# A change to a kernel

A Trainium2 kernel in Tile. Each change is traced through the code before it is run; then its result is given, and at the end why.

## The inputs

The reference program's inputs, by name, type and shape:

~~~text
L0_attn_a_x: float32 [2, 2048, 512]
L0_attn_a_W_rvk: float32 [1536, 512]
L0_attn_a_W_out: float32 [512, 512]
L0_attn_a_time_decay: float32 [512]
L0_attn_a_time_first: float32 [512]
L0_attn_b_in_proj_w: float32 [2048, 512]
L0_attn_b_conv_w: float32 [1024, 1, 4]
L0_attn_b_conv_b: float32 [1024]
L0_attn_b_x_proj_w: float32 [160, 1024]
L0_attn_b_dt_proj_w: float32 [1024, 128]
L0_attn_b_dt_proj_b: float32 [1024]
L0_attn_b_A_log: float32 [1024, 16]
L0_attn_b_D_param: float32 [1024]
L0_attn_b_out_proj_w: float32 [512, 1024]
L0_ffn_lut: float32 [16]
L0_ffn_gate_idx: int32 [1376, 512]
L0_ffn_up_idx: int32 [1376, 512]
L0_ffn_down_idx: int32 [512, 1376]
~~~

## The kernel

This version passes the check below.

~~~python
from contextlib import ExitStack
import concourse.bass as bass
import concourse.tile as tile
from concourse import mybir
from concourse.masks import make_identity
from concourse._compat import with_exitstack
F32 = mybir.dt.float32
I32 = mybir.dt.int32
AF = mybir.ActivationFunctionType
ALU = mybir.AluOpType
PSUM = bass.MemoryType.PSUM
DRAM = bass.MemoryType.DRAM
P = 128
NTOK = 4096
SEQ = 2048
C = 512
KC = C // P
FF = 1376
NF = (FF + P - 1) // P
NLUT = 16
DI = 1024
ND = DI // P
NS = 16
RK = 128
KCONV = 4
EPS = 1e-5
TA = 512
TB = 256
SLOTS = 32
NQ = NS // 4
def rows(i):
    return min(P, FF - i * P)
class Line:
    def __init__(self):
        self.items = []
    def at(self, t, fn, *args):
        self.items.append((t, len(self.items), fn, args))
    def emit(self):
        for _, _, fn, args in sorted(self.items, key=lambda item: item[:2]):
            fn(*args)
@with_exitstack
def block_kernel(ctx: ExitStack, tc: tile.TileContext, a: dict, out: bass.AP):
    nc = tc.nc
    V, S, G, PE = nc.vector, nc.scalar, nc.gpsimd, nc.tensor
    const = ctx.enter_context(tc.tile_pool(name="const", bufs=1))
    dram = ctx.enter_context(tc.tile_pool(name="dram", bufs=1, space=DRAM))
    ident = const.tile([P, P], F32, name="ident")
    make_identity(nc, ident)
    mhalf = const.tile([P, 4], F32, name="mhalf")
    G.memset(mhalf, -0.5)
    lut = const.tile([P, NLUT], F32, name="lut")
    nc.sync.dma_start(lut, a["lut"].partition_broadcast(P))
    wff = [dram.tile([P, 3 * C], F32, name=f"wff{i}") for i in range(NF)]
    x1d = [dram.tile([TA, C], F32, name=f"x1d{i}") for i in range(NTOK // TA)]
    def layernorm_T(xt, n, xnT, small, new_xn, trp):
        st = small.tile([P, n, 6], F32, tag="st", name="st")
        mv = small.tile([P, n, 2], F32, tag="mv", name="mv")
        rs = small.tile([P, n, 1], F32, tag="rs", name="rs")
        for j in range(n):
            V.bn_stats(st[:, j, :], xt(j))
            V.bn_aggr(mv[:, j, :], st[:, j, :])
        G.tensor_scalar(rs, mv[:, :, 1:2], EPS, None, ALU.add)
        G.tensor_tensor(rs[:, :, 0], rs[:, :, 0], mhalf[:, :n], ALU.pow)
        for j in range(n):
            xn = new_xn()
            V.tensor_scalar(xn, xt(j), mv[:, j, 0:1], rs[:, j, :], ALU.subtract, ALU.mult)
            tr = trp.tile([P, KC, P], F32, tag="mm", name="tr")
            for k in range(KC):
                PE.transpose(tr[:, k, :], xn[:, k * P : (k + 1) * P], ident)
            S.copy(xnT[:, :, j * P : (j + 1) * P], tr)
    with ExitStack() as pa:
        wpool = pa.enter_context(tc.tile_pool(name="a_w", bufs=1))
        xp = pa.enter_context(tc.tile_pool(name="a_x", bufs=2))
        xnp = pa.enter_context(tc.tile_pool(name="a_xn", bufs=2))
        small = pa.enter_context(tc.tile_pool(name="a_small", bufs=2))
        carp = pa.enter_context(tc.tile_pool(name="a_car", bufs=2))
        wk = pa.enter_context(tc.tile_pool(name="a_wk", bufs=11))
        lp = pa.enter_context(tc.tile_pool(name="a_lut", bufs=1))
        mmp = pa.enter_context(tc.tile_pool(name="a_mm", bufs=5, space=PSUM))
        lkp = pa.enter_context(tc.tile_pool(name="a_lk", bufs=3, space=PSUM))
        wcol = wpool.tile([P, KC], F32, name="wcol")
        ucol = wpool.tile([P, KC], F32, name="ucol")
        nc.sync.dma_start(wcol, a["time_decay"])
        nc.sync.dma_start(ucol, a["time_first"])
        S.activation(wcol, wcol, AF.Exp)
        V.tensor_scalar(wcol, wcol, -1.0, None, ALU.mult)
        wu = wpool.tile([P, KC], F32, name="wu")
        nwu = wpool.tile([P, KC], F32, name="nwu")
        V.tensor_tensor(wu, wcol, ucol, ALU.add)
        V.tensor_scalar(nwu, wu, -1.0, None, ALU.mult)
        wrvk = wpool.tile([P, KC, 3 * C], F32, name="wrvk")
        wout = wpool.tile([P, KC, C], F32, name="wout")
        def load_x(i):
            xt = xp.tile([P, TA // P, C], F32, tag="x", name="x")
            nc.sync.dma_start(
                xt, a["x"][i * TA : (i + 1) * TA, :].rearrange("(j p) c -> p j c", p=P)
            )
            return xt
        first = load_x(0)
        for k in range(KC):
            nc.sync.dma_start(wrvk[:, k, :], a["w_rvk"][k * P : (k + 1) * P, :])
        nc.sync.dma_start(wout, a["w_out"].rearrange("(k p) d -> p k d", p=P))
        poly = wpool.tile([P, NLUT], I32, name="poly")
        V.tensor_copy(poly, lut.bitcast(I32))
        for k in range(4):
            half = poly.rearrange("p (a t b) -> p a t b", t=2, b=1 << k)
            V.tensor_tensor(half[:, :, 1, :], half[:, :, 1, :], half[:, :, 0, :], ALU.bitwise_xor)
        def lookup(i):
            def it(name, bufs=1):
                return lp.tile([P, 3 * C], I32, tag=name, name=name, bufs=bufs)
            ix = it("ix", 2)
            nc.sync.dma_start(ix, a["idx"][i])
            m = [it(f"m{k}") for k in range(4)]
            for k in range(4):
                V.tensor_scalar(m[k], ix, 31 - k, 31, ALU.logical_shift_left,
                                ALU.arith_shift_right)
            m01 = it("m01")
            V.tensor_tensor(m01, m[0], m[1], ALU.bitwise_and)
            def low(to, hi):
                c = [poly[:, 4 * hi + i : 4 * hi + i + 1] for i in range(4)]
                V.tensor_scalar(to, m[0], c[1], c[0], ALU.bitwise_and, ALU.bitwise_xor)
                V.scalar_tensor_tensor(to, m[1], c[2], to, ALU.bitwise_and, ALU.bitwise_xor)
                V.scalar_tensor_tensor(to, m01, c[3], to, ALU.bitwise_and, ALU.bitwise_xor)
            g, t = it("g"), it("t", 2)
            low(t, 3)
            V.tensor_tensor(t, t, m[2], ALU.bitwise_and)
            low(g, 2)
            V.tensor_tensor(t, t, g, ALU.bitwise_xor)
            V.tensor_tensor(t, t, m[3], ALU.bitwise_and)
            low(g, 1)
            V.tensor_tensor(g, g, m[2], ALU.bitwise_and)
            V.tensor_tensor(t, t, g, ALU.bitwise_xor)
            low(g, 0)
            V.tensor_tensor(t, t, g, ALU.bitwise_xor)
            nc.sync.dma_start(wff[i], t.bitcast(F32))
        BF16 = mybir.dt.bfloat16
        rest = wpool.tile([P, NLUT], F32, name="rest")
        wide = wpool.tile([P, NLUT], F32, name="wide")
        V.tensor_copy(rest, lut)
        pieces = wpool.tile([P, 3, NLUT, P], BF16, name="pieces")
        for q in range(3):
            piece = wpool.tile([P, NLUT], BF16, name=f"piece{q}")
            V.tensor_copy(piece, rest)
            V.tensor_copy(wide, piece)
            V.tensor_tensor(rest, rest, wide, ALU.subtract)
            for j in range(NLUT):
                S.activation(pieces[:, q, j, :], ident, AF.Copy, scale=wide[:, j : j + 1])
        def lookup_pe(i):
            ix = lp.tile([P, 3 * C], I32, tag="ix", name="ix", bufs=2)
            nc.sync.dma_start(ix, a["idx"][i])
            ixb = lp.tile([P, 3 * C], BF16, tag="ixb", name="ixb", bufs=1)
            S.copy(ixb, ix)
            w = [lkp.tile([P, C], F32, tag="lk", name="lk") for _ in range(3)]
            for j in range(NLUT):
                one = lp.tile([P, 3 * C], BF16, tag="one", name="one", bufs=3)
                V.tensor_scalar(one, ixb, float(j), None, ALU.is_equal)
                for q in range(3):
                    for b in range(3):
                        PE.matmul(w[b], lhsT=pieces[:, q, j, :], rhs=one[:, b * C : (b + 1) * C],
                                  start=(j == 0 and q == 0), stop=(j == NLUT - 1 and q == 2))
            t = lp.tile([P, 3 * C], I32, tag="t", name="t", bufs=2)
            for b in range(3):
                S.copy(t.bitcast(F32)[:, b * C : (b + 1) * C], w[b])
            nc.sync.dma_start(wff[i], t.bitcast(F32))
        nchunk = NTOK // TA
        car = None
        for ci in range(nchunk):
            xt = first if ci == 0 else load_x(ci)
            xnT = xp.tile([P, KC, TA], F32, tag="xnT", name="xnT")
            layernorm_T(lambda j: xt[:, j, :], TA // P, xnT, small,
                        lambda: xnp.tile([P, C], F32, tag="xn", name="xn"), mmp)
            yT = xp.tile([P, KC, TA], F32, tag="yT", name="yT", bufs=1)
            for c in range(KC):
                def proj(which):
                    ps = mmp.tile([P, TA], F32, tag="mm", name="ps")
                    lo = which * C + c * P
                    for k in range(KC):
                        PE.matmul(ps, lhsT=wrvk[:, k, lo : lo + P], rhs=xnT[:, k, :],
                                  start=(k == 0), stop=(k == KC - 1))
                    return ps
                def t(name):
                    return wk.tile([P, TA], F32, tag="wk", name=name)
                k_ps, r_ps, v_ps = proj(2), proj(0), proj(1)
                w1 = wcol[:, c : c + 1]
                er = t("er")
                S.activation(er, r_ps, AF.Exp, scale=-1.0)
                st3 = wk.tile([P, 3, TA + 1], F32, tag="opq", name="opq", bufs=2)
                o, pp, qq = (st3[:, d, :] for d in range(3))
                if ci % (SEQ // TA) == 0:
                    V.memset(o[:, 0:1], -1e38)
                    V.memset(pp[:, 0:1], 0.0)
                    V.memset(qq[:, 0:1], 0.0)
                else:
                    S.copy(st3[:, :, 0], car[:, :, c])
                if c == 0:
                    nxt = carp.tile([P, 3, KC], F32, tag="car", name="car")
                old, new = slice(0, TA), slice(1, TA + 1)
                V.tensor_tensor_scan(o[:, new], w1.to_broadcast([P, TA]), k_ps, o[:, 0:1],
                                     ALU.add, ALU.max)
                e = t("e")
                V.scalar_tensor_tensor(e, o[:, old], w1, k_ps, ALU.add, ALU.subtract)
                a2, aa = (mmp.tile([P, TA], F32, tag="mm", name=n) for n in ("a2", "aa"))
                b2, bb, aaS = t("b2"), t("bb"), t("aaS")
                S.activation(b2, e, AF.Relu)
                S.activation(b2, b2, AF.Exp, scale=-1.0)
                S.activation(a2, e, AF.Relu, scale=-1.0)
                S.activation(a2, a2, AF.Exp, scale=-1.0)
                S.activation(bb, e, AF.Relu, bias=nwu[:, c : c + 1])
                S.activation(bb, bb, AF.Exp, scale=-1.0)
                S.activation(aaS, e, AF.Relu, bias=wu[:, c : c + 1], scale=-1.0)
                S.activation(aaS, aaS, AF.Exp, scale=-1.0)
                S.copy(aa, aaS)
                bv, vb = t("bv"), t("vb")
                V.tensor_tensor(bv, b2, v_ps, ALU.mult)
                V.tensor_tensor(vb, bb, v_ps, ALU.mult)
                V.tensor_tensor_scan(pp[:, new], a2, bv, pp[:, 0:1], ALU.mult, ALU.add)
                V.tensor_tensor_scan(qq[:, new], a2, b2, qq[:, 0:1], ALU.mult, ALU.add)
                S.copy(nxt[:, :, c], st3[:, :, TA])
                G.tensor_tensor(aaS, aaS, pp[:, old], ALU.mult)
                G.tensor_tensor(vb, aaS, vb, ALU.add)
                V.tensor_tensor(aa, aa, qq[:, old], ALU.mult)
                V.tensor_tensor(aa, aa, bb, ALU.add)
                V.scalar_tensor_tensor(aa, er, 1.0, aa, ALU.add, ALU.mult)
                V.reciprocal(aa, aa)
                V.tensor_tensor(yT[:, c, :], vb, aa, ALU.mult)
            car = nxt
            for j in range(TA // P):
                po = mmp.tile([P, C], F32, tag="mm", name="po")
                for k in range(KC):
                    PE.matmul(po, lhsT=yT[:, k, j * P : (j + 1) * P], rhs=wout[:, k, :],
                              start=(k == 0), stop=(k == KC - 1))
                V.tensor_tensor(xt[:, j, :], xt[:, j, :], po, ALU.add)
            nc.sync.dma_start(x1d[ci].rearrange("(j p) c -> p j c", p=P), xt)
            for i in range(NF * ci // nchunk, NF * (ci + 1) // nchunk):
                (lookup_pe if i % 2 else lookup)(i)
    with ExitStack() as pb:
        wpool = pb.enter_context(tc.tile_pool(name="b_w", bufs=1))
        xp = pb.enter_context(tc.tile_pool(name="b_x", bufs=8))
        wgup = pb.enter_context(tc.tile_pool(name="b_wgu", bufs=4))
        wsp = pb.enter_context(tc.tile_pool(name="b_ws", bufs=8))
        tp = pb.enter_context(tc.tile_pool(name="b_T", bufs=4))
        hp = pb.enter_context(tc.tile_pool(name="b_h", bufs=13))
        up = pb.enter_context(tc.tile_pool(name="b_u", bufs=2))
        dp = pb.enter_context(tc.tile_pool(name="b_d", bufs=2))
        dbp = pb.enter_context(tc.tile_pool(name="b_db", bufs=6))
        bcp = pb.enter_context(tc.tile_pool(name="b_bc", bufs=2))
        sgp = pb.enter_context(tc.tile_pool(name="b_sg", bufs=3))
        wk = pb.enter_context(tc.tile_pool(name="b_wk", bufs=2))
        small = pb.enter_context(tc.tile_pool(name="b_small", bufs=2))
        bcd_p = pb.enter_context(tc.tile_pool(name="b_bcd", bufs=2, space=DRAM))
        mmp = pb.enter_context(tc.tile_pool(name="b_mm", bufs=3, space=PSUM))
        yp = pb.enter_context(tc.tile_pool(name="b_y", bufs=2, space=PSUM))
        dap = pb.enter_context(tc.tile_pool(name="b_dA", bufs=3, space=PSUM))
        cw = wpool.tile([P, ND, KCONV], F32, name="cw")
        cb = wpool.tile([P, ND], F32, name="cb")
        dtb = wpool.tile([P, ND], F32, name="dtb")
        dcol = wpool.tile([P, ND], F32, name="dcol")
        acol = wpool.tile([P, ND, NS], F32, name="acol")
        for tl, nm in ((cw, "conv_w"), (cb, "conv_b"), (dtb, "dt_b"), (dcol, "D"), (acol, "A_log")):
            nc.sync.dma_start(tl, a[nm])
        S.activation(acol, acol, AF.Exp)
        V.tensor_scalar(acol, acol, -1.0, None, ALU.mult)
        diag = wpool.tile([P, ND, P], F32, name="diag")
        for c in range(ND):
            V.tensor_scalar(diag[:, c, :], ident, dcol[:, c : c + 1], None, ALU.mult)
        hst = wpool.tile([P, ND, NS], F32, name="hst")
        cst = wpool.tile([P, ND, KCONV - 1], F32, name="cst")
        wxp = wpool.tile([P, ND, RK + 2 * NS], F32, name="wxp")
        wdt = wpool.tile([P, DI], F32, name="wdt")
        nc.sync.dma_start(wxp, a["x_proj"].rearrange("(k p) d -> p k d", p=P))
        nc.sync.dma_start(wdt, a["dt_proj"])
        nchunk = NTOK // TB
        NJ = TB // P
        line = Line()
        xs = {}
        def mm(name="ps"):
            return mmp.tile([P, 2, TB], F32, tag="mm", name=name)
        def small_w(src):
            w = wsp.tile([P, C], F32, tag="w", name="w")
            nc.sync.dma_start(w, src)
            return w
        def load_x(ci):
            xs[ci] = []
            for j in range(NJ):
                x1 = xp.tile([P, C], F32, tag="x", name="x")
                r = (ci * TB + j * P) % TA
                nc.sync.dma_start(x1, x1d[(ci * TB + j * P) // TA][r : r + P, :])
                xs[ci].append(x1)
        def store_x(ci):
            for j in range(NJ):
                r = ci * TB + j * P
                nc.sync.dma_start(out[r : r + P, :], xs[ci][j])
            del xs[ci]
        def ln(t, ci, box):
            def stats():
                box["xnT"] = tp.tile([P, KC, TB], F32, tag="xnT", name="xnT")
                st = small.tile([P, NJ, 6], F32, tag="st", name="st")
                mv = small.tile([P, NJ, 2], F32, tag="mv", name="mv")
                rs = small.tile([P, NJ, 1], F32, tag="rs", name="rs")
                for j in range(NJ):
                    V.bn_stats(st[:, j, :], xs[ci][j])
                    V.bn_aggr(mv[:, j, :], st[:, j, :])
                G.tensor_scalar(rs, mv[:, :, 1:2], EPS, None, ALU.add)
                G.tensor_tensor(rs[:, :, 0], rs[:, :, 0], mhalf[:, :NJ], ALU.pow)
                box["mv"], box["rs"] = mv, rs
            def scale(j):
                box["xn", j] = wk.tile([P, C], F32, tag="xn", name="xn")
                V.tensor_scalar(box["xn", j], xs[ci][j], box["mv"][:, j, 0:1], box["rs"][:, j, :],
                                ALU.subtract, ALU.mult)
            def turn(j):
                tr = mmp.tile([P, KC, P], F32, tag="mm", name="tr")
                for k in range(KC):
                    PE.transpose(tr[:, k, :], box["xn", j][:, k * P : (k + 1) * P], ident)
                S.copy(box["xnT"][:, :, j * P : (j + 1) * P], tr)
            line.at(t, stats)
            for j in range(NJ):
                line.at(t + 0.7 + 0.1 * j, scale, j)
                line.at(t + 1.0 + 0.1 * j, turn, j)
        def residual(t, dt, ci, n, lhsT, rhs, loads):
            po = []
            def first():
                for j in range(NJ):
                    po.append(mmp.tile([P, C], F32, tag="mm", name="po"))
            def one(i):
                for j in range(NJ):
                    PE.matmul(po[j], lhsT=lhsT(i)[:, j * P : (j + 1) * P], rhs=rhs(i),
                              start=(i == 0), stop=(i == n - 1))
            def add(j):
                V.tensor_tensor(xs[ci][j], xs[ci][j], po[j], ALU.add)
            line.at(t, first)
            for i in range(n):
                line.at(t + dt * i - 4.0, loads, i)
                line.at(t + dt * i + 0.01, one, i)
            for j in range(NJ):
                line.at(t + dt * n + 0.2, add, j)
        def feed_forward(t, dt, td, dtd, ci):
            box, hT, wgu, wd, ps = {}, {}, {}, {}, {}
            ln(t - 1.8, ci, box)
            def load(i):
                wgu[i] = wgup.tile([P, 2, KC, P], F32, tag="wgu", name="wgu")
                nc.sync.dma_start(wgu[i].rearrange("p a k f -> p (a k f)"), wff[i][:, : 2 * C])
            def product(i):
                m = rows(i)
                ps[i] = mm()
                for j in range(2):
                    for k in range(KC):
                        PE.matmul(ps[i][:m, j, :], lhsT=wgu[i][:, j, k, :m], rhs=box["xnT"][:, k, :],
                                  start=(k == 0), stop=(k == KC - 1))
            def gate(i):
                m = rows(i)
                hT[i] = hp.tile([P, TB], F32, tag="hT", name="hT")
                S.activation(hT[i][:m], ps[i][:m, 0, :], AF.Silu)
                V.tensor_tensor(hT[i][:m], hT[i][:m], ps[i][:m, 1, :], ALU.mult)
            def load_d(i):
                wd[i] = small_w(wff[i][:, 2 * C :])
            for i in range(NF):
                ti = t + dt * i
                line.at(ti - 2.5 * max(1.0, dt), load, i)
                line.at(ti, product, i)
                line.at(t + dt * min(i | 1, NF - 1) + 0.75, gate, i)
            residual(td, dtd, ci, NF, lambda i: hT[i][: rows(i)], lambda i: wd[i][: rows(i)], load_d)
        def front(t, ci, box):
            ln(t - 1.8, ci, box)
            wi, xin, ps = {}, {}, {}
            def load(c):
                wi[c] = small_w(a["in_proj"][c])
            def product(cp):
                ps[cp] = mm()
                for j in range(2):
                    w = wi[2 * cp + j].rearrange("p (k f) -> p k f", k=KC)
                    for k in range(KC):
                        PE.matmul(ps[cp][:, j, :], lhsT=w[:, k, :], rhs=box["xnT"][:, k, :],
                                  start=(k == 0), stop=(k == KC - 1))
            def copy(cp):
                two = slice(2 * cp, 2 * cp + 2)
                x = xin[cp] = wk.tile([P, 2, TB + KCONV - 1], F32, tag="xin", name="xin")
                if ci % (SEQ // TB) == 0:
                    G.memset(x[:, :, : KCONV - 1], 0.0)
                else:
                    S.copy(x[:, :, : KCONV - 1], cst[:, two, :])
                S.copy(x[:, :, KCONV - 1 :], ps[cp])
                S.copy(cst[:, two, :], x[:, :, TB:])
                for j in range(2):
                    c = 2 * cp + j
                    S.activation(ps[cp][:, j, :], ps[cp][:, j, :], AF.Identity,
                                 bias=cb[:, c : c + 1], scale=cw[:, c, KCONV - 1 : KCONV])
            def taps(cp, j):
                c = 2 * cp + j
                for i in range(KCONV - 1):
                    V.scalar_tensor_tensor(ps[cp][:, j, :], xin[cp][:, j, i : i + TB],
                                           cw[:, c, i : i + 1], ps[cp][:, j, :], ALU.mult, ALU.add)
            def unit(cp):
                if cp == 0:
                    box["u"] = up.tile([P, ND, TB], F32, tag="u", name="u")
                S.activation(box["u"][:, 2 * cp : 2 * cp + 2, :], ps[cp], AF.Silu)
            for cp in range(ND // 2):
                tc_ = t + 1.6 * cp
                for j in range(2):
                    line.at(tc_ - 4.0 + 0.5 * j, load, 2 * cp + j)
                line.at(tc_, product, cp)
                line.at(tc_ + 0.7, copy, cp)
                for j in range(2):
                    line.at(tc_ + 1.1 + 0.5 * j, taps, cp, j)
                line.at(t + 1.6 * cp + 2.3, unit, cp)
            def x_product():
                p2 = mm()
                for j, (lo, m) in enumerate(((0, RK), (RK, 2 * NS))):
                    for c in range(ND):
                        PE.matmul(p2[:m, j, :], lhsT=wxp[:, c, lo : lo + m], rhs=box["u"][:, c, :],
                                  start=(c == 0), stop=(c == ND - 1))
                bcs = wk.tile([2 * NS, TB], F32, tag="bcs", name="bcs", bufs=1)
                S.copy(bcs, p2[: 2 * NS, 1, :])
                box["dtl"] = wk.tile([P, TB], F32, tag="dtl", name="dtl")
                S.copy(box["dtl"], p2[:, 0, :])
                box["bcd"] = bcd_p.tile([2 * NS, TB], F32, tag="bcd", name="bcd")
                nc.sync.dma_start(box["bcd"], bcs)
            line.at(t + 7.8, x_product)
            step_size(t + 9.5, box, 0)
            step_size(t + SLOTS / 2 + 9.5, box, 1)
        def step_size(t, box, half):
            ps, w1, lt = {}, {}, {}
            def product(q):
                if q == 0:
                    box["dl", half] = dp.tile([P, 4, TB], F32, tag="dl", name="dl")
                    box["du", half] = dp.tile([P, 4, TB], F32, tag="du", name="du")
                dl = box["dl", half]
                ps[q] = mm()
                for j in range(2):
                    c = 4 * half + 2 * q + j
                    PE.matmul(ps[q][:, j, :], lhsT=wdt[:, c * P : (c + 1) * P], rhs=box["dtl"],
                              start=True, stop=True)
                for j in range(2):
                    c = 4 * half + 2 * q + j
                    S.activation(dl[:, 2 * q + j, :], ps[q][:, j, :], AF.Relu, bias=dtb[:, c : c + 1])
                    S.activation(ps[q][:, j, :], ps[q][:, j, :], AF.Abs, bias=dtb[:, c : c + 1])
            def grow(q):
                S.activation(ps[q], ps[q], AF.Exp, scale=-1.0)
                w1[q] = wk.tile([P, 2, TB], F32, tag="w1", name="w1")
                S.activation(w1[q], ps[q], AF.Identity, bias=1.0)
            def log(q):
                lt[q] = wk.tile([P, 2, TB], F32, tag="lt", name="lt")
                S.activation(lt[q], w1[q], AF.Ln)
                V.scalar_tensor_tensor(w1[q], w1[q], 1.0, ps[q], ALU.subtract, ALU.subtract)
            def close(q):
                two = slice(2 * q, 2 * q + 2)
                dl, du = box["dl", half], box["du", half]
                G.tensor_tensor(dl[:, two, :], dl[:, two, :], lt[q], ALU.add)
                G.tensor_tensor(dl[:, two, :], dl[:, two, :], w1[q], ALU.subtract)
                G.tensor_tensor(du[:, two, :], dl[:, two, :],
                                box["u"][:, 4 * half + 2 * q : 4 * half + 2 * q + 2, :], ALU.mult)
            for q in range(2):
                line.at(t + 0.4 * q, product, q)
                line.at(t + 1.2 + 0.1 * q, grow, q)
                line.at(t + 1.8 + 0.1 * q, log, q)
                line.at(t + 2.6 + 0.6 * q, close, q)
        def scan(t, ci, box):
            y, sg, bs, cs, db, wi = {}, {}, {}, {}, {}, {}
            def load(half, q):
                for w, to in ((0, bs), (1, cs)):
                    b = to[half, q] = bcp.tile([P, 4, TB], F32, tag=f"bc{w}", name=f"bc{w}")
                    r = w * NS + 4 * q
                    nc.sync.dma_start(b, box["bcd"][r : r + 4, :].partition_broadcast(P))
            def load_g(c):
                wi[c] = small_w(a["in_proj"][ND + c])
            def gate(cp):
                ps = mm()
                for j in range(2):
                    w = wi[2 * cp + j].rearrange("p (k f) -> p k f", k=KC)
                    for k in range(KC):
                        PE.matmul(ps[:, j, :], lhsT=w[:, k, :], rhs=box["xnT"][:, k, :],
                                  start=(k == 0), stop=(k == KC - 1))
                wi["ps", cp] = ps
            def unit(cp):
                sg[cp] = sgp.tile([P, 2, TB], F32, tag="sg", name="sg")
                S.activation(sg[cp], wi["ps", cp], AF.Silu)
            def start_y(cp):
                y[cp] = yp.tile([P, 2, TB], F32, tag="y", name="y")
                for j in range(2):
                    c = 2 * cp + j
                    PE.matmul(y[cp][:, j, :], lhsT=diag[:, c, :], rhs=box["u"][:, c, :],
                              start=(j == 0), stop=False, skip_group_check=True)
            def grow(half, q, c4):
                d = db[half, q, c4] = dbp.tile([P, 4, TB], F32, tag="db", name="db")
                G.tensor_tensor(d, box["du", half][:, c4, :].unsqueeze(1).to_broadcast([P, 4, TB]),
                                bs[half, q], ALU.mult)
            def decay(half, q, c4, m):
                h = db[half, q, c4, m] = dap.tile([P, 2, TB], F32, tag="dA", name="h")
                for n in range(2):
                    col = 4 * q + 2 * m + n
                    S.activation(h[:, n, :], box["dl", half][:, c4, :], AF.Exp,
                                 scale=acol[:, 4 * half + c4, col : col + 1])
            def run(half, q, c4, m):
                h, d, c = db[half, q, c4, m], db[half, q, c4], 4 * half + c4
                for n in range(2):
                    col = 4 * q + 2 * m + n
                    first = 0.0 if ci % (SEQ // TB) == 0 else hst[:, c, col : col + 1]
                    V.tensor_tensor_scan(h[:, n, :], h[:, n, :], d[:, 2 * m + n, :], first,
                                         ALU.mult, ALU.add)
                two = slice(2 * m, 2 * m + 2)
                V.tensor_tensor(d[:, two, :], h, cs[half, q][:, two, :], ALU.mult)
            def keep(half, q, c4, m):
                h, c, col = db[half, q, c4, m], 4 * half + c4, 4 * q + 2 * m
                S.copy(hst[:, c, col : col + 2], h[:, :, TB - 1])
            def fold(half, q, c4):
                d = db[half, q, c4]
                G.tensor_tensor(d[:, 0:2, :], d[:, 0:2, :], d[:, 2:4, :], ALU.add)
                G.tensor_tensor(d[:, 0, :], d[:, 0, :], d[:, 1, :], ALU.add)
            def total(half, q, c4):
                c = 4 * half + c4
                PE.matmul(y[c // 2][:, c % 2, :], lhsT=ident, rhs=db[half, q, c4][:, 0, :],
                          start=False, stop=(q == NQ - 1 and c % 2 == 1), skip_group_check=True)
            def close(cp):
                V.tensor_tensor(box["u"][:, 2 * cp : 2 * cp + 2, :], sg[cp], y[cp], ALU.mult)
            for half in range(2):
                th = t + half * SLOTS / 2
                for cp in (2 * half, 2 * half + 1):
                    o = cp % 2
                    for j in range(2):
                        line.at(th - 5.0 + o + 0.4 * j, load_g, 2 * cp + j)
                    line.at(th - 1.0 + 1.5 * o, gate, cp)
                    line.at(th + 1.5, unit, cp)
                    line.at(th + 2.0 + 0.1 * o, start_y, cp)
                    line.at(th + SLOTS / 2 + 1.9 + o, close, cp)
                for q in range(NQ):
                    line.at(th + 4 * q - 4.0, load, half, q)
                    for c4 in range(4):
                        s, k = th + 4 * q + c4, (half, q, c4)
                        line.at(s - 2.0, grow, *k)
                        for m in range(2):
                            line.at(s - 1.1 + 0.5 * m, decay, *k, m)
                            line.at(s + 0.5 * m, run, *k, m)
                            line.at(s + 0.5 * m + 0.6, keep, *k, m)
                        line.at(s + 1.7, fold, *k)
                        line.at(s + 2.9, total, *k)
        def project(t, dt, ci, box):
            wo = {}
            def load(c):
                wo[c] = small_w(a["out_proj"][c * P : (c + 1) * P, :])
            residual(t, dt, ci, ND, lambda c: box["u"][:, c, :], lambda c: wo[c], load)
        for w in range(-1, nchunk + 1):
            t = SLOTS * w
            if w + 1 < nchunk:
                line.at(t - 6.0, load_x, w + 1)
                feed_forward(t + 0.3, 0.72, t + 8.6, 0.25, w + 1)
                boxes = {} if w < 0 else boxes
                boxes[w + 1] = {}
                front(t + 13.4, w + 1, boxes[w + 1])
            if 0 <= w < nchunk:
                scan(t, w, boxes[w])
            if w > 0:
                project(t + 4.6, 0.3, w - 1, boxes[w - 1])
                feed_forward(t + 13.0, 1.2, t + 27.0, 0.25, w - 1)
                line.at(t + 30.5, store_x, w - 1)
        line.emit()
def kernel(**inputs):
    import numpy as np
    import concourse.bacc as bacc
    from concourse.bass_utils import run_bass_kernel_spmd
    def get(name):
        return np.asarray(inputs[name])
    def slices(v, n):
        v = np.pad(v, ((0, 0), (0, n * P - v.shape[1])))
        v = v.reshape(v.shape[0] // P, P, n, P).transpose(2, 1, 0, 3)
        return v.reshape(n, P, -1)
    def cols(v):
        v = v.reshape(v.shape[0] // P, P, *v.shape[1:])
        return np.swapaxes(v, 0, 1)
    x = get("L0_attn_a_x")
    arrays = {
        "x": x.reshape(NTOK, C),
        "w_rvk": get("L0_attn_a_W_rvk").T,
        "w_out": get("L0_attn_a_W_out").T,
        "time_decay": cols(get("L0_attn_a_time_decay")),
        "time_first": cols(get("L0_attn_a_time_first")),
        "in_proj": slices(get("L0_attn_b_in_proj_w").T, 2 * ND),
        "conv_w": cols(get("L0_attn_b_conv_w").reshape(DI, KCONV)),
        "conv_b": cols(get("L0_attn_b_conv_b")),
        "x_proj": get("L0_attn_b_x_proj_w").T,
        "dt_proj": get("L0_attn_b_dt_proj_w").T,
        "dt_b": cols(get("L0_attn_b_dt_proj_b")),
        "A_log": cols(get("L0_attn_b_A_log")),
        "D": cols(get("L0_attn_b_D_param")),
        "out_proj": get("L0_attn_b_out_proj_w").T,
        "lut": get("L0_ffn_lut").reshape(1, NLUT),
        "idx": np.concatenate(
            [slices(get("L0_ffn_gate_idx").T, NF), slices(get("L0_ffn_up_idx").T, NF),
             np.pad(get("L0_ffn_down_idx").T, ((0, NF * P - FF), (0, 0))).reshape(NF, P, C)],
            axis=2,
        ),
    }
    nc = bacc.Bacc("TRN2", target_bir_lowering=False, num_devices=1)
    given, args = {}, {}
    for name, v in arrays.items():
        v = np.ascontiguousarray(v)
        given[f"in_{name}"] = v
        args[name] = nc.dram_tensor(
            f"in_{name}", v.shape, mybir.dt.from_np(v.dtype), kind="ExternalInput"
        ).ap()
    out = nc.dram_tensor("out_x", (NTOK, C), F32, kind="ExternalOutput").ap()
    with tile.TileContext(nc) as tc:
        block_kernel(tc, args, out)
    r = run_bass_kernel_spmd(nc, [given], core_ids=[0])
    return r.results[0]["out_x"].reshape(x.shape)
~~~

## The check

Each version is built for the chip and then run in the instruction-level simulator with its race detector on. The run must end, and the outputs must be finite and agree with the reference within bounds. A version can fail by a data race, a semaphore race, a deadlock, NaN or inf, wrong values, a read of memory that it has not written, or a refusal by the build. The simulator fills memory that was never written with NaN and refuses most reads of bytes that still belong to an earlier tile. Tile gives a tile its slot at its first write; tiles of one tag take their slots in the order in which the code first writes them, while other ready work may be reordered; a deadlock over slots is found when the kernel is built. The race detector takes semaphore waits and drains, with what follows from them, as order. Queue order serves between TensorE's matmuls and transposes, except in the row-tile case below; on another engine it does not order a compute instruction's write after an earlier compute instruction's read, whatever the distance. It also counts as data races, when nothing orders them, two engines on one PSUM bank and 32-partition quadrant, reads included; two matmuls from different row tiles of one tiling mode into one bank and quadrant; and two Pool instructions in which different Q7 cores both read or both write the same 16 partitions, the cores being counted from each operand's start partition. A wait on an engine's compute instruction covers its earlier compute instructions. Most reads of SBUF or PSUM bytes last written under another tensor's name are refused, padding included.

## Change 1, to the kernel above

~~~diff
--- before.py
+++ after.py
@@ -234,15 +234,15 @@
             for i in range(NF * ci // nchunk, NF * (ci + 1) // nchunk):
                 (lookup_pe if i % 2 else lookup)(i)
     with ExitStack() as pb:
+        NWS, LEAD = 18, 8.0
         wpool = pb.enter_context(tc.tile_pool(name="b_w", bufs=1))
         xp = pb.enter_context(tc.tile_pool(name="b_x", bufs=8))
-        wgup = pb.enter_context(tc.tile_pool(name="b_wgu", bufs=4))
-        wsp = pb.enter_context(tc.tile_pool(name="b_ws", bufs=8))
+        wsp = pb.enter_context(tc.tile_pool(name="b_ws", bufs=NWS))
         tp = pb.enter_context(tc.tile_pool(name="b_T", bufs=4))
-        hp = pb.enter_context(tc.tile_pool(name="b_h", bufs=13))
+        hp = pb.enter_context(tc.tile_pool(name="b_h", bufs=7))
         up = pb.enter_context(tc.tile_pool(name="b_u", bufs=2))
         dp = pb.enter_context(tc.tile_pool(name="b_d", bufs=2))
-        dbp = pb.enter_context(tc.tile_pool(name="b_db", bufs=6))
+        dbp = pb.enter_context(tc.tile_pool(name="b_db", bufs=7))
         bcp = pb.enter_context(tc.tile_pool(name="b_bc", bufs=2))
         sgp = pb.enter_context(tc.tile_pool(name="b_sg", bufs=3))
         wk = pb.enter_context(tc.tile_pool(name="b_wk", bufs=2))
@@ -260,9 +260,6 @@
             nc.sync.dma_start(tl, a[nm])
         S.activation(acol, acol, AF.Exp)
         V.tensor_scalar(acol, acol, -1.0, None, ALU.mult)
-        diag = wpool.tile([P, ND, P], F32, name="diag")
-        for c in range(ND):
-            V.tensor_scalar(diag[:, c, :], ident, dcol[:, c : c + 1], None, ALU.mult)
         hst = wpool.tile([P, ND, NS], F32, name="hst")
         cst = wpool.tile([P, ND, KCONV - 1], F32, name="cst")
         wxp = wpool.tile([P, ND, RK + 2 * NS], F32, name="wxp")
@@ -271,14 +268,35 @@
         nc.sync.dma_start(wdt, a["dt_proj"])
         nchunk = NTOK // TB
         NJ = TB // P
+        GATES = 1.4, 2.05, 24.7, 27.3
+        FRONT = 5.3, 5.95, 7.3, 8.0
+        F2 = 8.7, 9.8, 12.4, 13.7, 15.0, 16.0
+        F1 = 20.7, 22.0, 23.4, 25.4, 26.7, 28.7
         line = Line()
         xs = {}
         def mm(name="ps"):
             return mmp.tile([P, 2, TB], F32, tag="mm", name=name)
-        def small_w(src):
-            w = wsp.tile([P, C], F32, tag="w", name="w")
-            nc.sync.dma_start(w, src)
-            return w
+        class Stream:
+            def __init__(self):
+                self.wanted = []
+            def piece(self, first, last, src):
+                box = {}
+                self.wanted.append((first, len(self.wanted), last, src, box))
+                return box
+            def lay(self):
+                self.wanted.sort(key=lambda p: p[:2])
+                free = []
+                for n, (first, _, last, src, box) in enumerate(self.wanted):
+                    t = first - LEAD
+                    if n >= NWS:
+                        t = max(t, max(free[: n - NWS + 1]) + 0.001)
+                    assert t < first, (n, t, first)
+                    free.append(last)
+                    line.at(t, self.load, src, box)
+            def load(self, src, box):
+                box["w"] = wsp.tile([P, C], F32, tag="w", name="w")
+                nc.sync.dma_start(box["w"], src)
+        stream = Stream()
         def load_x(ci):
             xs[ci] = []
             for j in range(NJ):
@@ -302,11 +320,14 @@
                     V.bn_aggr(mv[:, j, :], st[:, j, :])
                 G.tensor_scalar(rs, mv[:, :, 1:2], EPS, None, ALU.add)
                 G.tensor_tensor(rs[:, :, 0], rs[:, :, 0], mhalf[:, :NJ], ALU.pow)
-                box["mv"], box["rs"] = mv, rs
+                nrs = small.tile([P, NJ, 1], F32, tag="nrs", name="nrs")
+                G.tensor_scalar(nrs, rs, -1.0, None, ALU.mult)
+                box["mv"], box["rs"], box["nrs"] = mv, rs, nrs
             def scale(j):
                 box["xn", j] = wk.tile([P, C], F32, tag="xn", name="xn")
-                V.tensor_scalar(box["xn", j], xs[ci][j], box["mv"][:, j, 0:1], box["rs"][:, j, :],
-                                ALU.subtract, ALU.mult)
+                nm = small.tile([P, 1], F32, tag=f"nm{j}", name="nm")
+                S.activation(nm, box["mv"][:, j, 0:1], AF.Copy, scale=box["nrs"][:, j, :])
+                S.activation(box["xn", j], xs[ci][j], AF.Identity, bias=nm, scale=box["rs"][:, j, :])
             def turn(j):
                 tr = mmp.tile([P, KC, P], F32, tag="mm", name="tr")
                 for k in range(KC):
@@ -316,60 +337,77 @@
             for j in range(NJ):
                 line.at(t + 0.7 + 0.1 * j, scale, j)
                 line.at(t + 1.0 + 0.1 * j, turn, j)
-        def residual(t, dt, ci, n, lhsT, rhs, loads):
+        def residual(t, dt, ci, n, lhsT, src):
             po = []
+            w = [stream.piece(t + dt * i, t + dt * i + 0.01, src(i)) for i in range(n)]
             def first():
                 for j in range(NJ):
                     po.append(mmp.tile([P, C], F32, tag="mm", name="po"))
             def one(i):
+                lw = lhsT(i)
+                m = lw.shape[0]
                 for j in range(NJ):
-                    PE.matmul(po[j], lhsT=lhsT(i)[:, j * P : (j + 1) * P], rhs=rhs(i),
+                    PE.matmul(po[j], lhsT=lw[:, j * P : (j + 1) * P], rhs=w[i]["w"][:m],
                               start=(i == 0), stop=(i == n - 1))
             def add(j):
                 V.tensor_tensor(xs[ci][j], xs[ci][j], po[j], ALU.add)
             line.at(t, first)
             for i in range(n):
-                line.at(t + dt * i - 4.0, loads, i)
-                line.at(t + dt * i + 0.01, one, i)
+                line.at(t + dt * i + 0.005, one, i)
             for j in range(NJ):
-                line.at(t + dt * n + 0.2, add, j)
-        def feed_forward(t, dt, td, dtd, ci):
-            box, hT, wgu, wd, ps = {}, {}, {}, {}, {}
-            ln(t - 1.8, ci, box)
-            def load(i):
-                wgu[i] = wgup.tile([P, 2, KC, P], F32, tag="wgu", name="wgu")
-                nc.sync.dma_start(wgu[i].rearrange("p a k f -> p (a k f)"), wff[i][:, : 2 * C])
-            def product(i):
-                m = rows(i)
-                ps[i] = mm()
-                for j in range(2):
+                line.at(t + dt * n + 0.1, add, j)
+        def feed_forward(t_ln, times, td, dtd, ci):
+            box, hT, ps = {}, {}, {}
+            ln(t_ln, ci, box)
+            def product(w, m, to):
+                w = w["w"].rearrange("p (k f) -> p k f", k=KC)
+                for k in range(KC):
+                    PE.matmul(to[:m], lhsT=w[:, k, :m], rhs=box["xnT"][:, k, :],
+                              start=(k == 0), stop=(k == KC - 1))
+            def half(i, j, w):
+                if i + 1 < NF:
+                    ps[i, j] = mm("pgu"[j : j + 2])
+                    for n in range(2):
+                        product(w[n], P, ps[i, j][:, n, :])
+                else:
+                    if j == 0:
+                        ps[i, 0] = ps[i, 1] = mm()
+                    product(w[0], rows(i), ps[i, j][:, j, :])
+            def gate(i):
+                h = hp.tile([P, 2, TB], F32, tag="hT", name="hT")
+                hT[i], hT[i + 1] = h[: rows(i), 0, :], h[:, 1, :]
+                if i + 1 < NF:
+                    S.activation(h, ps[i, 0], AF.Silu)
+                else:
+                    m = rows(i)
+                    S.activation(h[:m, 0, :], ps[i, 0][:m, 0, :], AF.Silu)
+                ps[i, "h"] = h
+            def close(i):
+                h = ps[i, "h"]
+                if i + 1 < NF:
+                    V.tensor_tensor(h, h, ps[i, 1], ALU.mult)
+                else:
+                    m = rows(i)
+                    V.tensor_tensor(h[:m, 0, :], h[:m, 0, :], ps[i, 0][:m, 1, :], ALU.mult)
+            for i, ti in zip(range(0, NF, 2), times):
+                d = 0.65 if i + 1 < NF else 0.3
+                for j in range(2):
+                    tj = ti + d * j
+                    w = [stream.piece(tj, tj + 0.01, wff[i + n][:, j * C : (j + 1) * C])
+                         for n in range(min(2, NF - i))]
+                    line.at(tj + 0.005, half, i, j, w)
+                line.at(ti + d + 0.25, gate, i)
+                line.at(ti + 2 * d + 0.15, close, i)
+            residual(td, dtd, ci, NF, lambda i: hT[i], lambda i: wff[i][:, 2 * C :])
+        def front(t_ln, times, tx, ci, box):
+            ln(t_ln, ci, box)
+            xin, ps = {}, {}
+            def product(cp, w):
+                ps[cp] = mm()
+                for j in range(2):
+                    wj = w[j]["w"].rearrange("p (k f) -> p k f", k=KC)
                     for k in range(KC):
-                        PE.matmul(ps[i][:m, j, :], lhsT=wgu[i][:, j, k, :m], rhs=box["xnT"][:, k, :],
-                                  start=(k == 0), stop=(k == KC - 1))
-            def gate(i):
-                m = rows(i)
-                hT[i] = hp.tile([P, TB], F32, tag="hT", name="hT")
-                S.activation(hT[i][:m], ps[i][:m, 0, :], AF.Silu)
-                V.tensor_tensor(hT[i][:m], hT[i][:m], ps[i][:m, 1, :], ALU.mult)
-            def load_d(i):
-                wd[i] = small_w(wff[i][:, 2 * C :])
-            for i in range(NF):
-                ti = t + dt * i
-                line.at(ti - 2.5 * max(1.0, dt), load, i)
-                line.at(ti, product, i)
-                line.at(t + dt * min(i | 1, NF - 1) + 0.75, gate, i)
-            residual(td, dtd, ci, NF, lambda i: hT[i][: rows(i)], lambda i: wd[i][: rows(i)], load_d)
-        def front(t, ci, box):
-            ln(t - 1.8, ci, box)
-            wi, xin, ps = {}, {}, {}
-            def load(c):
-                wi[c] = small_w(a["in_proj"][c])
-            def product(cp):
-                ps[cp] = mm()
-                for j in range(2):
-                    w = wi[2 * cp + j].rearrange("p (k f) -> p k f", k=KC)
-                    for k in range(KC):
-                        PE.matmul(ps[cp][:, j, :], lhsT=w[:, k, :], rhs=box["xnT"][:, k, :],
+                        PE.matmul(ps[cp][:, j, :], lhsT=wj[:, k, :], rhs=box["xnT"][:, k, :],
                                   start=(k == 0), stop=(k == KC - 1))
             def copy(cp):
                 two = slice(2 * cp, 2 * cp + 2)
@@ -393,15 +431,13 @@
                 if cp == 0:
                     box["u"] = up.tile([P, ND, TB], F32, tag="u", name="u")
                 S.activation(box["u"][:, 2 * cp : 2 * cp + 2, :], ps[cp], AF.Silu)
-            for cp in range(ND // 2):
-                tc_ = t + 1.6 * cp
-                for j in range(2):
-                    line.at(tc_ - 4.0 + 0.5 * j, load, 2 * cp + j)
-                line.at(tc_, product, cp)
-                line.at(tc_ + 0.7, copy, cp)
-                for j in range(2):
-                    line.at(tc_ + 1.1 + 0.5 * j, taps, cp, j)
-                line.at(t + 1.6 * cp + 2.3, unit, cp)
+            for cp, tp_ in enumerate(times):
+                w = [stream.piece(tp_, tp_ + 0.01, a["in_proj"][2 * cp + j]) for j in range(2)]
+                line.at(tp_ + 0.005, product, cp, w)
+                line.at(tp_ + 0.7, copy, cp)
+                for j in range(2):
+                    line.at(tp_ + 0.95 + 0.35 * j, taps, cp, j)
+                line.at(tp_ + 1.75, unit, cp)
             def x_product():
                 p2 = mm()
                 for j, (lo, m) in enumerate(((0, RK), (RK, 2 * NS))):
@@ -414,9 +450,7 @@
                 S.copy(box["dtl"], p2[:, 0, :])
                 box["bcd"] = bcd_p.tile([2 * NS, TB], F32, tag="bcd", name="bcd")
                 nc.sync.dma_start(box["bcd"], bcs)
-            line.at(t + 7.8, x_product)
-            step_size(t + 9.5, box, 0)
-            step_size(t + SLOTS / 2 + 9.5, box, 1)
+            line.at(tx, x_product)
         def step_size(t, box, half):
             ps, w1, lt = {}, {}, {}
             def product(q):
@@ -449,36 +483,29 @@
                 G.tensor_tensor(du[:, two, :], dl[:, two, :],
                                 box["u"][:, 4 * half + 2 * q : 4 * half + 2 * q + 2, :], ALU.mult)
             for q in range(2):
-                line.at(t + 0.4 * q, product, q)
-                line.at(t + 1.2 + 0.1 * q, grow, q)
-                line.at(t + 1.8 + 0.1 * q, log, q)
-                line.at(t + 2.6 + 0.6 * q, close, q)
-        def scan(t, ci, box):
+                tq = t + 1.9 * q
+                line.at(tq, product, q)
+                line.at(tq + 0.8, grow, q)
+                line.at(tq + 1.4, log, q)
+                line.at(tq + 2.2, close, q)
+        def scan(t, gates, ci, box):
             y, sg, bs, cs, db, wi = {}, {}, {}, {}, {}, {}
             def load(half, q):
                 for w, to in ((0, bs), (1, cs)):
                     b = to[half, q] = bcp.tile([P, 4, TB], F32, tag=f"bc{w}", name=f"bc{w}")
                     r = w * NS + 4 * q
                     nc.sync.dma_start(b, box["bcd"][r : r + 4, :].partition_broadcast(P))
-            def load_g(c):
-                wi[c] = small_w(a["in_proj"][ND + c])
-            def gate(cp):
+            def gate(cp, w):
                 ps = mm()
                 for j in range(2):
-                    w = wi[2 * cp + j].rearrange("p (k f) -> p k f", k=KC)
+                    wj = w[j]["w"].rearrange("p (k f) -> p k f", k=KC)
                     for k in range(KC):
-                        PE.matmul(ps[:, j, :], lhsT=w[:, k, :], rhs=box["xnT"][:, k, :],
+                        PE.matmul(ps[:, j, :], lhsT=wj[:, k, :], rhs=box["xnT"][:, k, :],
                                   start=(k == 0), stop=(k == KC - 1))
-                wi["ps", cp] = ps
+                wi[cp] = ps
             def unit(cp):
                 sg[cp] = sgp.tile([P, 2, TB], F32, tag="sg", name="sg")
-                S.activation(sg[cp], wi["ps", cp], AF.Silu)
-            def start_y(cp):
-                y[cp] = yp.tile([P, 2, TB], F32, tag="y", name="y")
-                for j in range(2):
-                    c = 2 * cp + j
-                    PE.matmul(y[cp][:, j, :], lhsT=diag[:, c, :], rhs=box["u"][:, c, :],
-                              start=(j == 0), stop=False, skip_group_check=True)
+                S.activation(sg[cp], wi[cp], AF.Silu)
             def grow(half, q, c4):
                 d = db[half, q, c4] = dbp.tile([P, 4, TB], F32, tag="db", name="db")
                 G.tensor_tensor(d, box["du", half][:, c4, :].unsqueeze(1).to_broadcast([P, 4, TB]),
@@ -507,20 +534,25 @@
                 G.tensor_tensor(d[:, 0, :], d[:, 0, :], d[:, 1, :], ALU.add)
             def total(half, q, c4):
                 c = 4 * half + c4
+                if q == 0 and c % 2 == 0:
+                    y[c // 2] = yp.tile([P, 2, TB], F32, tag="y", name="y")
                 PE.matmul(y[c // 2][:, c % 2, :], lhsT=ident, rhs=db[half, q, c4][:, 0, :],
-                          start=False, stop=(q == NQ - 1 and c % 2 == 1), skip_group_check=True)
+                          start=(q == 0 and c % 2 == 0), stop=(q == NQ - 1 and c % 2 == 1),
+                          skip_group_check=True)
             def close(cp):
+                for j in range(2):
+                    c = 2 * cp + j
+                    V.scalar_tensor_tensor(y[cp][:, j, :], box["u"][:, c, :], dcol[:, c : c + 1],
+                                           y[cp][:, j, :], ALU.mult, ALU.add)
                 V.tensor_tensor(box["u"][:, 2 * cp : 2 * cp + 2, :], sg[cp], y[cp], ALU.mult)
             for half in range(2):
                 th = t + half * SLOTS / 2
                 for cp in (2 * half, 2 * half + 1):
-                    o = cp % 2
-                    for j in range(2):
-                        line.at(th - 5.0 + o + 0.4 * j, load_g, 2 * cp + j)
-                    line.at(th - 1.0 + 1.5 * o, gate, cp)
-                    line.at(th + 1.5, unit, cp)
-                    line.at(th + 2.0 + 0.1 * o, start_y, cp)
-                    line.at(th + SLOTS / 2 + 1.9 + o, close, cp)
+                    tg = gates[cp]
+                    w = [stream.piece(tg, tg + 0.01, a["in_proj"][ND + 2 * cp + j]) for j in range(2)]
+                    line.at(tg + 0.005, gate, cp, w)
+                    line.at(tg + 0.8, unit, cp)
+                    line.at(th + SLOTS / 2 + 0.2 + 1.9 * (cp % 2), close, cp)
                 for q in range(NQ):
                     line.at(th + 4 * q - 4.0, load, half, q)
                     for c4 in range(4):
@@ -529,29 +561,37 @@
                         for m in range(2):
                             line.at(s - 1.1 + 0.5 * m, decay, *k, m)
                             line.at(s + 0.5 * m, run, *k, m)
-                            line.at(s + 0.5 * m + 0.6, keep, *k, m)
+                            line.at(s + 0.5 * m + 0.35, keep, *k, m)
                         line.at(s + 1.7, fold, *k)
                         line.at(s + 2.9, total, *k)
         def project(t, dt, ci, box):
-            wo = {}
-            def load(c):
-                wo[c] = small_w(a["out_proj"][c * P : (c + 1) * P, :])
-            residual(t, dt, ci, ND, lambda c: box["u"][:, c, :], lambda c: wo[c], load)
-        for w in range(-1, nchunk + 1):
+            residual(t, dt, ci, ND, lambda c: box["u"][:, c, :],
+                     lambda c: a["out_proj"][c * P : (c + 1) * P, :])
+        boxes = {}
+        for w in range(-2, nchunk + 1):
             t = SLOTS * w
-            if w + 1 < nchunk:
-                line.at(t - 6.0, load_x, w + 1)
-                feed_forward(t + 0.3, 0.72, t + 8.6, 0.25, w + 1)
-                boxes = {} if w < 0 else boxes
+            if 0 <= w < nchunk:
+                scan(t, [t + g - 3.0 * (w == 0 and g < 5) for g in GATES], w, boxes[w])
+                step_size(t + (9.3 if w > 0 else -6.0), boxes[w], 1)
+            if w > 0:
+                project(t + 2.7, 0.32, w - 1, boxes[w - 1])
+                feed_forward(t + 5.4, [t + f for f in F2], t + 16.5, 0.33, w - 1)
+                line.at(t + 20.5, store_x, w - 1)
+            if w == 0:
+                line.at(t - 1.0, load_x, 1)
+                feed_forward(t - 0.5, [t + 1.2 + 1.31 * i for i in range(6)], t + 8.4, 0.33, 1)
+            if -1 <= w < nchunk - 1:
                 boxes[w + 1] = {}
-                front(t + 13.4, w + 1, boxes[w + 1])
-            if 0 <= w < nchunk:
-                scan(t, w, boxes[w])
-            if w > 0:
-                project(t + 4.6, 0.3, w - 1, boxes[w - 1])
-                feed_forward(t + 13.0, 1.2, t + 27.0, 0.25, w - 1)
-                line.at(t + 30.5, store_x, w - 1)
-        line.emit()
+                late = 8.7 if w == 0 else 0.0
+                front(t + 2.6 + 1.1 * late, [t + f + late for f in FRONT], t + 11.0 + late, w + 1,
+                      boxes[w + 1])
+                step_size(t + 22.0, boxes[w + 1], 0)
+            if w != -1 and w + 2 < nchunk:
+                line.at(t + 18.0, load_x, w + 2)
+                feed_forward(t + 18.8, [t + f for f in F1], t + 29.5, 0.33, w + 2)
+        stream.lay()
+        with tc.manual_schedule():
+            line.emit()
 def kernel(**inputs):
     import numpy as np
     import concourse.bacc as bacc
~~~

### Trace

1. Hunks in order.
 - Pools: `b_wgu` goes; `b_ws` 8 to 18 slots of 2 KiB; `b_h` 13 to 7 (tiles now 2 KiB); `b_db` 6 to 7.
 - `diag` goes; `dcol` moves into `close`.
 - Time tables `GATES`, `FRONT`, `F2`, `F1`; class `Stream` lays the streamed weight loads on tag `w`.
 - `ln`: new `nrs`, `nm`; normalisation moves to ScalarE.
 - `residual`, `feed_forward`, `front`: pair tiles and new times on `mm` (3 PSUM banks).
 - `step_size`, `scan`: new times; `keep` at +0.35; `total` opens the `y` bank; `close` adds the D term.
 - Main loop from w = -2; emission inside `tc.manual_schedule()`.

2. Space. Per partition, in KiB: weights about 10.6, x 16, w 36, xnT 16, hT 14, u 16, dl and du 16, db 28, bc 16, sg 6, wk about 19, small and const about 1. That is about 195 of the 208 that the Trainium skill's SBUF page gives as usable. PSUM stays 3 + 2 + 3 = 8 banks. It fits.

3. Stream. Does a load ever come before its slot's last reader? For n >= 18, `t = max(t, max(free[: n - NWS + 1]) + 0.001)` includes piece n-18. `last` is use + 0.01, and the matmul is emitted at use + 0.005, so every reader is emitted first. Load times never decrease, because `first` is sorted and the prefix maximum grows, so loads keep piece order. The densest spells use about two pieces per 0.65 or three per unit, so 18 pieces span several units; `assert t < first` has room. For NF = 11 the last pair takes `min(2, NF - i)` = 1 piece, and `half` uses only `w[0]`. Closed.

4. `ln`. `nm` = mean × (-rstd) through `AF.Copy` with a pointer scale; then Identity with bias `nm` and scale `rs` gives (x - mean)·rstd. `nrs` is written by Pool from `rs` on the same partitions, hence the same cores. All bias and scale operands are [P,1] in SBUF, legal for ScalarE. The values equal the old ones to rounding.

5. `feed_forward` data. For i = 0, `ps[0,0]` holds gate columns of slices 0 and 1, `ps[0,1]` the up columns. `S.activation(h, ps[i, 0], AF.Silu)` then `V.tensor_tensor(h, h, ps[i, 1], ALU.mult)` is right. The second column half's `start=True` clears bits only, not the finished first half's data. For i = 10, rows(10) = 96; both products go to one tile, columns j = 0 and 1, on [:96]. The residual takes `h[:96, 0, :]` and `w[10]["w"][:96]`. Rows 96 to 127 and `hT[11]` are never read. No unwritten read.

6. `y` bank. Is the removed `start_y` fully replaced? `total` at q = 0, even c has `start=True`, clearing bits over the whole 2 KiB bank; odd c follows with `start=False` onto clear bits and overwrites. Later q accumulate. Then `close` adds u·D with one PSUM input, `y`, and SBUF `u`; the output is fp32 PSUM. Totals end at th+15.9 for cp even and th+17.9 for odd; `close` comes at 16.2 and 18.1. The next half first writes at 18.9 and 20.9, so two slots suffice.

7. Program order now counts, so the other tags.
 - `dA`, 3 slots: decay at s-1.1, keep at s+0.35, life 1.45, a new tile each 0.5: at most 3. With the old 0.6 the fourth `decay` on ScalarE would precede the `keep` it waits for, also on ScalarE; the change removes that cycle.
 - `db`: life 4.9, one per unit, 5 of 7. `bc`: life at most 7.5, one per 4, 2 of 2.
 - `sg`: units at 2.2, 2.85, 25.5, 28.1; closes at 16.2, 18.1, 32.2, 34.1; at most 3.
 - `u`: from 7.05 to 68.95, period 32, third at 71.05: 2 of 2.
 - `dl`: half 0 from 22.0 to 46.4, half 1 from 41.3 to 62.4, next at 54.0: 2 of 2.
 - `x`: load at 18.0, store 98.5 later: 4 chunks, 8 tiles. `dtl`: new at 43.0, old last read 43.2: 2 of 2.
 - `hT`: 6 per pass; F1's last read is at 33.3 and the next gate at 41.6. `xnT`: at most 3 of 4.

8. `mm`, 3 slots, a middle window. 2.055 gate to 2.85, with two `po` from 2.705 to 5.36: 3. Turn at 3.6: 3. Front tiles 5.305-7.05, 5.955-7.70, 7.305-9.05, 8.005-9.75, with a turn at 6.4: at most 3. F2 slice pair 0: `ps[0,0]` 8.705 to the gate at 9.6. `step_size` half 1 takes a tile at 9.3 until 10.7. Then `half(0,1)` at 9.355 asks for another while front's last (9.75), `ps[0,0]` (9.6) and the step tile are live. That is a fourth tile, in windows 1 to 14.

9. Does that fourth tile close a cycle? The matmul on TensorE must wait for the first release, `S.activation(h, ps[i, 0], AF.Silu)` at 9.6. That reads matmuls emitted at 8.705, before the blocked one. The ScalarE entries between 9.355 and 9.6 are a `decay`, whose freeing `keep` comes before it at 9.35, and the VectorE `run` and Pool `grow` results they need, like their other inputs, are written earlier. None needs a TensorE instruction after 9.355. With each engine's queue in written order, the wait ends: a stall and no cycle. If `manual_schedule` demanded a release earlier in the single written list, the build would stop here; its body is not printed.

10. The rest of `mm`: 9.805, 10.455 and 11.2 hold at 3; `ps[8,1]` closes at 16.45, before `po` at 16.505, with the i = 10 tile to 16.75: 3. F1 with the steps at 22.0 and 23.9 and gates at 24.705 and 27.305 peaks at 3. The last `po` ends at 33.23, before the gate at 33.405. Window 0 with `late` 8.7: `po` end 12.13, `ln` 12.17, fronts at 14.0 on; at most 3.

11. Order of the data. F1 of chunk w+1 adds by 1.23, front's stats at 2.6. `close` of half 1 at 34.1, project at 34.7. The add at 5.36, F2's stats at 5.4. For w = 0, `step_size` half 1 at -6.0 follows x_product at -21. Gates read `boxes[w]["xnT"]`, kept until 27.3 of its window. Chunk 0 enters at w = -2, chunk 1 at w = 0, chunk 2 on through F1. Each chunk gets every stage once.

12. Weighing. Values, flags, operands and space close. The riskiest access is `half(0,1)`'s first write to a fourth `mm` tile at 9.355; the line that closes it is the gate's Silu, which waits on nothing behind it. The remaining risk is a slot deadlock at the build over that same tile, resting on unseen behaviour. The forecast is a pass.

Verdict before the run: it passes the check (chance of passing: 62 in 100).

### Result

The version passed the check.

## Why change 1 passed

A near version deadlocked:

~~~text
DeadlockException: Deadlock detected!
Tile w_4194 (needed by I-4195, InstDMACopy from kernel.py::298) is waiting for a slot of tag 'w' (without tag= or offset=, a tile's tag is its name) of pool 'b_ws' (bufs=18); all of that tag's slots are held by w_4071, w_4073, w_4075, w_4077, w_4079, w_4081, w_4083, w_4085, w_4087, w_4089, w_4091, w_4093, w_4095, w_4097, w_4103, w_4105, w_4107, w_4109.
Tile h_4157 (needed by I-4158, InstActivation from kernel.py::516) is waiting for a slot of tag 'dA' of pool 'b_dA' (bufs=3); all of that tag's slots are held by h_4113, h_4122, h_4137.
If the tiles on a line above must be live at the same time, raise bufs= for their tag or give some of them another tag.
[cut]
~~~

From that version to this one (the hunks that bear on the fault; 3 others are left out):

~~~diff
--- before.py
+++ after.py
@@ -561,5 +562,5 @@
                             line.at(s - 1.1 + 0.5 * m, decay, *k, m)
                             line.at(s + 0.5 * m, run, *k, m)
-                            line.at(s + 0.5 * m + 0.6, keep, *k, m)
+                            line.at(s + 0.5 * m + 0.35, keep, *k, m)
                         line.at(s + 1.7, fold, *k)
                         line.at(s + 2.9, total, *k)
~~~

The deciding place is the three-slot `dA` tag. A `decay` on ScalarE first writes a tile at x; it is freed only after its `keep`, `S.copy(hst[:, c, col : col + 2], h[:, :, TB - 1])`, also on ScalarE. New tiles come at x+0.5, x+1.0 and x+1.5. With `line.at(s + 0.5 * m + 0.35, keep, *k, m)` the keep is at x+1.45, before the fourth `decay`, so three slots serve.

The near version wrote `+ 0.6`: the keep fell at x+1.7, behind the fourth `decay`. That `decay` waits for a slot which only a later instruction of its own engine can free. The message shows it: h_4157, needed by the InstActivation I-4158, waits while h_4113, h_4122 and h_4137 hold all of `dA`. The line for w_4194 on `b_ws` is likely a consequence: loads wait on matmuls that stand behind the stalled ScalarE.

The deciding rule comes from the code's times and the message: under `tc.manual_schedule()` each engine keeps written order, so a release must not stand behind its waiter on one engine. The body of `manual_schedule` is not printed. Moving `keep` alone was not run.

On a chip. No chip run of this version is shown, and a pass in the simulator leaves that open.

The trace in hindsight. The forecast was right. Step 7 decided it: life 1.45 against a new tile each 0.5, and it named the cycle that 0.6 would make. Four steps hold false numbers. Step 3: "The densest spells use about two pieces per 0.65 or three per unit"; `F1` at 26.7 and 27.35 with the gate at 27.3 makes six from 26.7 to 27.35. Step 7: "F1's last read is at 33.3"; it is 29.5 + 0.33 × 10 + 0.005 = 32.805. Two are smaller slips. Step 2: the weights listed as about 10.6 KiB come to 10,560 bytes, about 10.3 KiB. Step 10: at 11.2 two `mm` tiles are live, `ps[2,1]` and the step tile, not 3. None changes a finding. Step 9 rested on the unprinted body of `manual_schedule`; the pass settles that the fourth `mm` request at 9.355 only stalls.

To carry over. When a kernel goes to a hand-written schedule, count for each tag whether the instruction that frees a slot is written before the first write that needs it whenever both run on one engine.
